# A change to a kernel

A Trainium2 kernel in raw Bass. Each change is traced through the code before it is run; then its result is given, and at the end why.

## The inputs

From the reference program:

~~~python
kernel_name = 'mk_vit_tower_d1_tok_img256_r4_f80869'
~~~

The reference program's inputs, by name, type and shape:

~~~text
x: float32 [16, 1, 224, 224]
L0_tok_W: float32 [64, 64]
L0_tok_b: float32 [64]
L0_attn_W_ih: float32 [64, 64]
L0_attn_W_hh: float32 [64, 64]
L0_attn_b_ih: float32 [64]
L0_attn_b_hh: float32 [64]
L0_ffn_gate_w: float32 [64, 16]
L0_ffn_gate_b: float32 [16]
L0_ffn_w1: float32 [16, 64, 128]
L0_ffn_b1: float32 [16, 128]
L0_ffn_w2: float32 [16, 128, 64]
L0_ffn_b2: float32 [16, 64]
L0_ffn_gamma: float32 [64]
L0_ffn_beta: float32 [64]
~~~

## The kernel

This version passes the check below. Parts that the changes do not touch are left out, as marked.

~~~python
import concourse.bass as bass
from concourse import mybir
from contextlib import ExitStack
def vit_tower_kernel(nc, x_in, tok, cell_w, cell_b, gate_w, gate_b,
                     w1, b1, w2, b2, gamma, beta, out):
    f32 = mybir.dt.float32
    f32r = mybir.dt.float32r
    i32 = mybir.dt.int32
    ALU = mybir.AluOpType
    ACT = mybir.ActivationFunctionType
    X = mybir.AxisListType.X
    D = cell_w.shape[2]
    STEPS = out.shape[0]
    P = out.shape[1]
    TILES = out.shape[2]
    TOK = P * TILES
    HALF = TOK // 2
    E = w1.shape[1]
    Q = E // 2
    F = w1.shape[2]
    K_IN = tok.shape[1] - 1
    PAIRS = (TILES + 1) // 2
    EVEN = 2 * PAIRS
    FIRST = P * PAIRS
    REST = TOK - FIRST
    W = D + 1 + E
    EPS = 1e-5
    FAR = -1.0e30
    RING = 4
    LANES = 3
    PARTS = 4
    assert 2 * D == 128 and K_IN == D and PAIRS * W <= 512 and F == 128 and FIRST <= 512 and HALF <= 512 and EVEN * D <= 512
    assert Q % RING == 0 and (STEPS - 4) % 2 == 0
    gates_dram = nc.dram_tensor("gates_dram", (STEPS, E, EVEN * P), f32)
    h2_dram = nc.dram_tensor("h2_dram", (STEPS, P, TILES, W), f32)
    ctx = ExitStack()
    with ctx:
        def sb(name, shape, dt=f32):
            return ctx.enter_context(nc.sbuf_tensor(name, shape, dt))
        def ps(name, banks):
            return ctx.enter_context(nc.psum_tensor(name, [128, 512 * banks], f32))
        def sem(name):
            return ctx.enter_context(nc.semaphore(name))
        busy = sb("busy", [128, 512], f32r)
        tokt = sb("tokt", [D, K_IN + 1])
        tokw = sb("tokw", [2 * D, W])
        tokb = sb("tokb", [P, W])
        cell = sb("cell", [2 * D, 2, D])
        rbias = sb("rbias", [2 * D, 2])
        rb = sb("rb", [2 * D, 1])
        w1f = sb("w1f", [2 * D, E, F])
        w1hi = sb("w1hi", [2 * D, E, F], f32r)
        w1lo = sb("w1lo", [2 * D, E, F], f32r)
        gw = sb("gw", [D, E])
        b1c = sb("b1c", [F, E])
        w2s = sb("w2s", [F, E, D])
        w2sum = sb("w2sum", [F, E])
        b2f = sb("b2f", [2 * D, Q])
        b2c = sb("b2c", [2 * D, Q])
        gbias = sb("gbias", [P, E])
        gam = sb("gam", [P, D])
        bet = sb("bet", [P, D])
        ident = sb("ident", [128, 128])
        rank_i = sb("rank_i", [P, E], i32)
        rank = sb("rank", [P, E])
        nhalf = sb("nhalf", [P, TILES])
        fold = sb("fold", [2 * D, W])
        cen = sb("cen", [P, TILES, D])
        sq = sb("sq", [P, LANES, TILES, D + 1])
        var = sb("var", [P, LANES, TILES])
        inv_std = sb("inv_std", [P, LANES, TILES])
        xcur = [sb(f"xcur{i}", [2 * D, FIRST]) for i in range(2)]
        h1 = [sb(f"h1_{i}", [P, TILES, W]) for i in range(2)]
        xn1 = sb("xn1", [P, TILES, D])
        state = sb("state", [2 * D, 2, FIRST])
        h2 = sb("h2", [P, TILES, W])
        x2 = sb("x2", [P, TILES, D])
        x2hl = sb("x2hl", [P, TILES, 2, D], f32r)
        xt = [sb(f"xt{i}", [2 * D, TOK], f32r) for i in range(2)]
        lg = sb("lg", [P, TILES, E])
        hit = sb("hit", [P, TILES, E])
        best = [sb(f"best{i}", [P, TILES, E]) for i in range(2)]
        tv = sb("tv", [P, 9, TILES])
        gates = sb("gates", [P, EVEN, E])
        gt = sb("gt", [2 * E, FIRST])
        spread = [sb(f"spread{i}", [2 * D, Q, TOK]) for i in range(2)]
        hexp = [sb(f"hexp{i}", [F, TOK]) for i in range(RING)]
        prod = [sb(f"prod{i}", [2 * D, TOK]) for i in range(RING)]
        acc = [sb(f"acc{i}", [2 * D, TOK]) for i in range(2)]
        h2c = sb("h2c", [P, TILES, W])
        h2b = sb("h2b", [P, TILES, D])
        yn = sb("yn", [P, TILES, D])
        yo = sb("yo", [P, TILES, D])
        pZ = [ps(f"pZ{i}", 2) for i in range(2)]
        pO = ps("pO", 2)
        pA = ps("pA", 1)
        pB = ps("pB", 1)
        class Chain:
            def __init__(self, name, stages):
                self.sem, self.stages = sem(name), stages.split()
            def wait(self, eng, step, stage):
                eng.wait_ge(self.sem, step * len(self.stages) + self.stages.index(stage) + 1)
        EMBED = Chain("embed_stage", "square var rstd")
        TURN = Chain("turn_stage", "norm turned xn1t_odd xn1t")
        STATE = Chain("state_stage", "pre hid_odd hid hid_turned h2_even h2")
        MIX = Chain("mix_stage", "square var rstd x2 hi lo turned_a turned_b xt_a xt_b")
        GATE = Chain("gate_stage", "scaled biased max1 hit1 ranked1 first1 best1 without "
                                   "max2 hit2 ranked2 first2 best2 diff exp den p1 p2 g1 g2 gates turned gt")
        CLOSE = Chain("close_stage", "turned center_a center square var rstd")
        FINISH = Chain("finish_stage", "norm gamma out")
        LAST = Chain("last_close_stage", "turned center square var rstd norm out_a out_b")
        busy_set = sem("busy_set")
        embed_loaded = sem("embed_weights_loaded")
        cell_loaded = sem("cell_weights_loaded")
        gate_loaded = sem("w1_and_gate_weights_loaded")
        experts_loaded = sem("expert_weights_loaded")
        xload = [sem(f"x_loaded_{i}") for i in range(2)]
        consts = sem("constants_set")
        rb_set = sem("rb_set")
        rank_set = sem("rank_set")
        w1_high = sem("w1_high_parts")
        w1_low = sem("w1_low_parts")
        h1_biased = sem("h1_biased")
        tokb_made = sem("embed_bias_made")
        weights_made = sem("centred_weights_made")
        h1_made = sem("h1_made")
        h1_kept = sem("h1_kept")
        h2_stored = sem("h2_stored")
        h2_loaded = sem("h2_loaded")
        h2b_set = sem("h2b_set")
        gamma_applied = sem("last_gamma_applied")
        gt_stored = sem("gates_stored")
        first_spread = sem("first_pair_spread")
        spread_in = [sem(f"spread_loaded_{i}") for i in range(PARTS)]
        w2_summed = sem("w2_summed")
        w2_centred = sem("w2_centred")
        b2_turned = sem("b2_centred_by_pe")
        b2_centred = sem("b2_centred")
        z_ready = sem("z_ready")
        h_ready = sem("h_ready")
        y_ready = sem("y_ready")
        p_ready = sem("product_ready")
        summed = sem("product_summed")
        stored = sem("out_stored")
        def halves(tensor):
            return tensor[:, :].rearrange("p (b c) -> p b c", b=2)[:, :, 0:HALF]
        def tiles_of(bank):
            return bank[0:P, 0:TILES * D].rearrange("p (i d) -> p i d", d=D)
        def wide_tiles(bank, n, base=0):
            return bank[0:P, base:base + n * W].rearrange("p (i w) -> p i w", w=W)
        some_tiles = (slice(0, TILES, 2), slice(1, TILES, 2))
        wide = (wide_tiles(pA, PAIRS), wide_tiles(pB, TILES - PAIRS))
        wide_z = [(wide_tiles(z, PAIRS), wide_tiles(z, TILES - PAIRS, 512)) for z in pZ]
        w1_parts = (slice(0, Q), slice(Q, E))
        def embedded_in(s):
            return wide_z[s - 1] if s in (1, 2) else wide
        def xn1_turned_in(s):
            return pZ[1] if s == 1 else pA
        def gates_turned_in(s):
            return pO if known(s, 1) else pB
        def over_d(ap):
            return ap.unsqueeze(2).to_broadcast([P, TILES, D])
        def over_e(ap):
            return ap.unsqueeze(2).to_broadcast([P, TILES, E])
        def over_tiles(ap, n):
            return ap.unsqueeze(1).to_broadcast([P, TILES, n])
        def known(value, bound):
            return isinstance(value, int) and value < bound
        def run(eng, body):
            body(0, 0, experts=True, gate=True, mix=True, embed=True)
            for t in range(1, STEPS - 3, 2):
                body(t, 1, experts=True, gate=True, mix=True, embed=True, close=True)
                body(t + 1, 0, experts=True, gate=True, mix=True, embed=True, close=True)
            body(STEPS - 3, 1, experts=True, gate=True, mix=True, close=True)
            body(STEPS - 2, 0, experts=True, gate=True, close=True)
            body(STEPS - 1, 1, experts=True, close=True)
        LAST_PARTS = (slice(0, PAIRS), slice(PAIRS, TILES))
        block = ctx.enter_context(nc.Block())
        embed_loads = [(gw[:, :], gate_w), (tokt[:, :], tok)]
        cell_loads = [(cell[:, :, :], cell_w), (rbias[:, :], cell_b)]
        gate_loads = [(w1f[0:D, :, :], w1), (w1f[D:2 * D, :, :], w1),
                      (gbias[:, :], gate_b.partition_broadcast(P))]
        expert_loads = [(b1c[:, :], b1), (w2s[:, :, :], w2), (b2f[:, :], b2),
                         (gam[:, :], gamma.partition_broadcast(P)), (bet[:, :], beta.partition_broadcast(P))]
        CELL_LOADED = 16 * len(cell_loads)
        GATE_LOADED = 16 * len(gate_loads)
        EXPERTS_LOADED = 16 * len(expert_loads)
        fills = [(fold[:, 0:D], -1.0 / D), (fold[:, D:D + 1], 1.0 / D),
                 (ident[:, :], 0.0), (sq[:, :, :, D:D + 1], EPS), (nhalf[:, :], -0.5), (state[:, :, :], 0.0),
                 (gates[:, :, :], 0.0)]
        FOLD_SET, EPS_SET, STATE_SET = 4, 6, 8
        RANK_SET, IDENT_SET = len(fills) + 3, len(fills) + 4
        @block.sync
        def _(sp):
            def load_x(s):
                if not known(s, 2):
                    sp.wait_ge(h1_made, s - 2 + 1)
                for k, (first, n) in enumerate(((0, FIRST), (FIRST, REST))):
                    sp.dma_start(xcur[s % 2][k * D:(k + 1) * D, 0:n],
                                 x_in[:, bass.ds(s * TOK + first, n)]).then_inc(xload[s % 2], 16)
            def keep_h2(s):
                STATE.wait(sp, s, "h2")
                sp.dma_start(h2_dram[bass.ds(s, 1), :, :, :].rearrange("s p i d -> (s p) i d"),
                             h2[:, :, :]).then_inc(h2_stored, 16)
            def fetch_h2(s):
                if not known(s, 1):
                    sp.wait_ge(h2b_set, 2 * s)
                sp.wait_ge(h2_stored, 16 * s + 16)
                sp.dma_start(h2c[:, :, :], h2_dram[bass.ds(s, 1), :, :, :].rearrange("s p i d -> (s p) i d"))\
                    .then_inc(h2_loaded, 16)
            def spread_gates(s, par):
                GATE.wait(sp, s, "gt")
                rows = gates_dram[bass.ds(s, 1), :, :].rearrange("s e (i c) -> (s e) i c", i=PAIRS)
                for k in range(2):
                    n = TILES // 2 + 1 - k
                    sp.dma_start(rows[:, 0:n, k * P:(k + 1) * P],
                                 gt[k * E:(k + 1) * E, 0:n * P].rearrange("e (i p) -> e i p", p=P))\
                        .then_inc(gt_stored, 16)
                sp.wait_ge(gt_stored, 32 * s + 32)
                if not known(s, 2):
                    sp.wait_ge(p_ready, (s - 1) * 2 * Q)
                pieces = [(part * (Q // PARTS), Q // PARTS, spread_in[part]) for part in range(PARTS)]
                if known(s, 1):
                    pieces[0:1] = [(0, 1, first_spread), (1, Q // PARTS - 1, spread_in[0])]
                for q0, n, landed in pieces:
                    for k in range(2):
                        src = gates_dram[bass.ds(s, 1), :, 0:TOK].rearrange("s (q k) n -> k s q n", k=2)[k]
                        sp.dma_start(spread[par][k * D:(k + 1) * D, q0:q0 + n, :],
                                     src[:, q0:q0 + n, :].to_broadcast([D, n, TOK])).then_inc(landed, 16)
            def store(s):
                FINISH.wait(sp, s, "out")
                sp.dma_start(out[bass.ds(s, 1), :, :, :].rearrange("s p i d -> (s p) i d"), yo[:, :, :])\
                    .then_inc(stored, 16)
            def body(t, par, experts=False, gate=False, mix=False, embed=False, close=False):
                if embed and known(t + 4, STEPS):
                    load_x(t + 4)
                if close and not known(t, 2):
                    fetch_h2(t - 2)
                if mix:
                    keep_h2(t + 2)
                if gate:
                    spread_gates(t + 1, 1 - par)
                if close and not known(t, 2):
                    store(t - 2)
                if known(STEPS - 1 - t, 1):
                    fetch_h2(t - 1)
                    fetch_h2(t)
                    store(t - 1)
            load_x(0)
            for dst, src in embed_loads:
                sp.dma_start(dst, src).then_inc(embed_loaded, 16)
            for dst, src in cell_loads:
                sp.dma_start(dst, src).then_inc(cell_loaded, 16)
            load_x(1)
            for dst, src in gate_loads:
                sp.dma_start(dst, src).then_inc(gate_loaded, 16)
            load_x(2)
            for dst, src in expert_loads:
                sp.dma_start(dst, src).then_inc(experts_loaded, 16)
            load_x(3)
            keep_h2(0)
            spread_gates(0, 0)
            keep_h2(1)
            run(sp, body)
            for stage, some in zip(("out_a", "out_b"), LAST_PARTS):
                LAST.wait(sp, 0, stage)
                sp.dma_start(out[STEPS - 1, :, some, :], yo[:, some, :]).then_inc(stored, 16)
            sp.wait_ge(stored, 16 * STEPS + 32)
        @block.gpsimd
        def _(pool):
            for k, (dst, value) in enumerate(fills[:2]):
                if k:
                    pool.wait_ge(consts, k)
                nc.gpsimd.memset(dst, value).then_inc(consts, 1)
            for k in range(2):
                pool.wait_ge(consts, 2 + k)
                rows = fold[k * D:(k + 1) * D, 0:D]
                nc.gpsimd.affine_select(out=rows, in_=rows, compare_op=ALU.not_equal, fill=1.0 - 1.0 / D,
                                        base=0, pattern=[[-1, D]], channel_multiplier=1).then_inc(consts, 1)
            for k, (dst, value) in enumerate(fills[2:]):
                pool.wait_ge(consts, FOLD_SET + k)
                nc.gpsimd.memset(dst, value).then_inc(consts, 1)
            pool.wait_ge(consts, RANK_SET - 1)
            nc.gpsimd.iota(rank_i[:, :], pattern=[[-1, E]], base=E, channel_multiplier=0).then_inc(consts, 1)
            pool.wait_ge(consts, RANK_SET)
            nc.gpsimd.affine_select(out=ident[:, :], in_=ident[:, :], compare_op=ALU.not_equal, fill=1.0,
                                    base=0, pattern=[[-1, 128]], channel_multiplier=1).then_inc(consts, 1)
            pool.wait_ge(consts, IDENT_SET)
            nc.gpsimd.memset(yo[:, :, :], 0.0).then_inc(stored, 16)
            def rstd(chain, s, lane):
                chain.wait(pool, s, "var")
                if chain is EMBED and not known(s, 1):
                    TURN.wait(pool, s - 1, "norm")
                nc.gpsimd.tensor_tensor(inv_std[:, lane, :], var[:, lane, :], nhalf[:, :], ALU.pow)\
                    .then_inc(chain.sem, 1)
            def bias_h1(s, par):
                pool.wait_ge(h1_kept, 2 * s + 2)
                nc.gpsimd.tensor_tensor(h1[par][:, :, :], h1[par][:, :, :], over_tiles(tokb[:, :], W), ALU.add)\
                    .then_inc(h1_biased, 1)
            def add_beta(s):
                pool.wait_ge(experts_loaded, EXPERTS_LOADED)
                pool.wait_ge(h2_loaded, 16 * s + 16)
                if not known(s, 1):
                    FINISH.wait(pool, s - 1, "out")
                nc.gpsimd.tensor_tensor(h2b[:, :, :], h2c[:, :, 0:D], over_tiles(bet[:, :], D), ALU.add)\
                    .then_inc(h2b_set, 1)
            def add_mean(s):
                pool.wait_ge(h2b_set, 2 * s + 1)
                nc.gpsimd.tensor_tensor(h2b[:, :, :], h2b[:, :, :], h2c[:, :, D:D + 1].to_broadcast([P, TILES, D]),
                                        ALU.add).then_inc(h2b_set, 1)
            def apply_gamma(s):
                FINISH.wait(pool, s, "norm")
                nc.gpsimd.tensor_tensor(yn[:, :, :], yn[:, :, :], over_tiles(gam[:, :], D), ALU.mult)\
                    .then_inc(FINISH.sem, 1)
            def close_out(s):
                FINISH.wait(pool, s, "gamma")
                pool.wait_ge(h2b_set, 2 * s + 2)
                pool.wait_ge(stored, 16 * s + 16)
                nc.gpsimd.tensor_tensor(yo[:, :, :], yn[:, :, :], h2b[:, :, :], ALU.add).then_inc(FINISH.sem, 1)
            def second_layer_begun(t, q):
                pool.wait_ge(y_ready, 2 * (t * Q + q) + 1)
            def last_body():
                t = STEPS - 1
                for s in (t - 2, t - 1):
                    rstd(CLOSE, s, 2)
                    add_beta(s)
                    add_mean(s)
                    apply_gamma(s)
                    close_out(s)
            def body(t, par, experts=False, gate=False, mix=False, embed=False, close=False):
                late = close and not known(t, 2)
                if known(STEPS - 1 - t, 1):
                    last_body()
                    return
                if late:
                    rstd(CLOSE, t - 2, 2)
                    second_layer_begun(t, 0)
                    add_beta(t - 2)
                    second_layer_begun(t, 1)
                    add_mean(t - 2)
                if embed:
                    if close:
                        second_layer_begun(t, 2)
                    bias_h1(t + 3, 1 - par)
                if late:
                    second_layer_begun(t, 3)
                    apply_gamma(t - 2)
                if embed:
                    rstd(EMBED, t + 3, 0)
                if late:
                    second_layer_begun(t, 4)
                    close_out(t - 2)
                if mix:
                    rstd(MIX, t + 2, 1)
            rstd(EMBED, 0, 0)
            rstd(EMBED, 1, 0)
            rstd(MIX, 0, 1)
            rstd(EMBED, 2, 0)
            rstd(MIX, 1, 1)
            run(pool, body)
            rstd(LAST, 0, 2)
        @block.scalar
        def _(act):
            def keep_h1(s, par):
                act.wait_ge(h1_made, s + 1)
                if not known(s, 2):
                    STATE.wait(act, s - 2, "h2")
                for some, fresh in zip(some_tiles, wide):
                    nc.scalar.activation(h1[par][:, some, :], fresh, ACT.Copy).then_inc(h1_kept, 1)
            def keep_xt(s, par):
                MIX.wait(act, s, "turned_b")
                if not known(s, 2):
                    act.wait_ge(summed, (s - 2) * Q + 1)
                nc.scalar.activation(xt[par][:, 0:FIRST], pA[:, 0:FIRST], ACT.Copy).then_inc(MIX.sem, 1)
                nc.scalar.activation(xt[par][:, FIRST:TOK], pB[:, 0:REST], ACT.Copy).then_inc(MIX.sem, 1)
            def square(chain, s, stage, lane, centred):
                chain.wait(act, s, stage)
                nc.scalar.activation(sq[:, lane, :, 0:D], centred, ACT.Square, scale=D ** -0.5).then_inc(chain.sem, 1)
            def square_h1(s, par):
                if known(s, 3):
                    act.wait_ge(h1_kept, 2 * s + 2)
                else:
                    act.wait_ge(h1_biased, s - 2)
                if not known(s, 1):
                    EMBED.wait(act, s - 1, "rstd")
                nc.scalar.activation(sq[:, 0, :, 0:D], h1[par][:, :, 0:D], ACT.Square, scale=D ** -0.5)\
                    .then_inc(EMBED.sem, 1)
            def close_norm(s):
                CLOSE.wait(act, s, "rstd")
                if not known(s, 1):
                    FINISH.wait(act, s - 1, "out")
                for i in range(TILES):
                    last = nc.scalar.activation(yn[:, i, :], cen[:, i, :], ACT.Copy, scale=inv_std[:, 2, i:i + 1])
                last.then_inc(FINISH.sem, 1)
            def keep_xn1t(s):
                turned = xn1_turned_in(s)
                TURN.wait(act, s, "turned")
                if not known(s, 1):
                    STATE.wait(act, s - 1, "pre")
                if known(s, 1):
                    act.wait_ge(consts, STATE_SET)
                nc.scalar.activation(state[D:2 * D, 1, 0:REST], turned[D:2 * D, 0:REST], ACT.Copy).then_inc(TURN.sem, 1)
                nc.scalar.activation(state[0:D, 0, :], turned[0:D, 0:FIRST], ACT.Copy).then_inc(TURN.sem, 1)
            def new_hidden(s):
                STATE.wait(act, s, "pre")
                nc.scalar.activation(state[0:D, 1, 0:REST], pA[0:D, 0:REST], ACT.Tanh, bias=rb[0:D, 0:1])\
                    .then_inc(STATE.sem, 1)
                nc.scalar.activation(state[D:2 * D, 0, :], pA[D:2 * D, 0:FIRST], ACT.Tanh, bias=rb[D:2 * D, 0:1])\
                    .then_inc(STATE.sem, 1)
            def high_part(s):
                MIX.wait(act, s, "x2")
                nc.scalar.activation(x2hl[:, :, 0, :], x2[:, :, :], ACT.Copy).then_inc(MIX.sem, 1)
            def exp_gap(s):
                GATE.wait(act, s, "diff")
                nc.scalar.activation(tv[:, 5, :], tv[:, 4, :], ACT.Exp).then_inc(GATE.sem, 1)
            def keep_gt(s):
                GATE.wait(act, s, "turned")
                if not known(s, 1):
                    act.wait_ge(gt_stored, 32 * s)
                nc.scalar.activation(gt[:, :], gates_turned_in(s)[0:2 * E, 0:FIRST], ACT.Copy).then_inc(GATE.sem, 1)
            def square_h2(s):
                STATE.wait(act, s, "h2")
                nc.scalar.activation(sq[:, 1, :, 0:D], h2[:, :, 0:D], ACT.Square, scale=D ** -0.5).then_inc(MIX.sem, 1)
            def w1_high_part(k):
                act.wait_ge(gate_loaded, GATE_LOADED)
                some = w1_parts[k]
                nc.scalar.activation(w1hi[:, some, :], w1f[:, some, :], ACT.Copy).then_inc(w1_high, 1)
            def relu(t, u):
                n = t * E + u
                if known(n, 1):
                    act.wait_ge(experts_loaded, EXPERTS_LOADED)
                act.wait_ge(z_ready, n + 1)
                if not known(n, RING):
                    act.wait_ge(y_ready, 2 * ((n - RING) // 2) + 2)
                nc.scalar.activation(hexp[u % RING][:, :].rearrange("p (b c) -> p b c", b=2), halves(pZ[u % 2]),
                                     ACT.Relu, bias=b1c[:, u:u + 1]).then_inc(h_ready, 1)
# ... lines 437 to 459 left out
            def last_body():
                t = STEPS - 1
                for u in range(0, 4):
                    relu(t, u)
# ... lines 464 to 470 left out
                for u in range(12, 16):
                    relu(t, u)
            def body(t, par, experts=False, gate=False, mix=False, embed=False, close=False):
                if known(t, 1):
                    first_body()
                    return
                if known(STEPS - 1 - t, 1):
                    last_body()
                    return
                relu(t, 0)
                relu(t, 1)
                if gate:
                    keep_xt(t + 1, 1 - par)
                relu(t, 2)
                relu(t, 3)
                if not known(t, 2):
                    close_norm(t - 2)
                if embed:
                    keep_h1(t + 3, 1 - par)
                relu(t, 4)
                relu(t, 5)
                if mix:
                    keep_xn1t(t + 2)
                relu(t, 6)
                if gate:
                    exp_gap(t + 1)
                relu(t, 7)
                if mix:
                    new_hidden(t + 2)
                if embed:
                    square_h1(t + 3, 1 - par)
                relu(t, 8)
                relu(t, 9)
                if gate:
                    keep_gt(t + 1)
                relu(t, 10)
                relu(t, 11)
                if mix:
                    square_h2(t + 2)
                for u in range(12, 16):
                    relu(t, u)
                if mix:
                    high_part(t + 2)
                square(CLOSE, t - 1, "center", 2, cen[:, :, :])
# ... lines 515 to 538 left out
            run(act, body)
            FINISH.wait(act, STEPS - 2, "norm")
            LAST.wait(act, 0, "turned")
            nc.scalar.activation(cen[:, :, :], tiles_of(pA), ACT.Copy).then_inc(LAST.sem, 1)
            square(LAST, 0, "center", 2, cen[:, :, :])
        @block.vector
        def _(dve):
            def norm_var(chain, s, lane):
                chain.wait(dve, s, "square")
                nc.vector.tensor_reduce(var[:, lane, :], sq[:, lane, :, :], X, ALU.add).then_inc(chain.sem, 1)
            def norm_scale(chain, s, lane, dst, centred):
                chain.wait(dve, s, "rstd")
                nc.vector.tensor_tensor(dst, centred, over_d(inv_std[:, lane, :]), ALU.mult)\
                    .then_inc(chain.sem, 1)
            def scale_h1(s, par):
                EMBED.wait(dve, s, "rstd")
                if not known(s, 1):
                    TURN.wait(dve, s - 1, "xn1t")
                nc.vector.tensor_tensor(xn1[:, :, :], h1[par][:, :, 0:D], over_d(inv_std[:, 0, :]), ALU.mult)\
                    .then_inc(TURN.sem, 1)
            def keep_h1(s, par):
                dve.wait_ge(h1_made, s + 1)
                if not known(s, 2):
                    STATE.wait(dve, s - 2, "h2")
                for some, n, fresh in zip(some_tiles, (PAIRS, TILES - PAIRS), embedded_in(s)):
                    nc.vector.tensor_tensor(h1[par][:, some, :], fresh, tokb[:, :].unsqueeze(1).to_broadcast([P, n, W]),
                                            ALU.add).then_inc(h1_kept, 1)
            def add_state(s, par):
                STATE.wait(dve, s, "hid_turned")
                if not known(s, 1):
                    dve.wait_ge(h2_stored, 16 * s)
                for some, fresh in zip(some_tiles, wide):
                    nc.vector.tensor_tensor(h2[:, some, :], fresh, h1[par][:, some, :], ALU.add).then_inc(STATE.sem, 1)
            def close_center(s):
                CLOSE.wait(dve, s, "turned")
                if not known(s, 1):
                    FINISH.wait(dve, s - 1, "norm")
                for bank, some, n in ((pA, slice(0, PAIRS), PAIRS), (pB, slice(PAIRS, TILES), TILES - PAIRS)):
                    nc.vector.tensor_reduce(cen[:, some, :], bank[0:P, 0:n * 2 * D].rearrange("p (i k d) -> p i d k", k=2, d=D),
                                            X, ALU.add).then_inc(CLOSE.sem, 1)
            def low_part(s):
                MIX.wait(dve, s, "hi")
                nc.vector.tensor_tensor(x2hl[:, :, 1, :], x2[:, :, :], x2hl[:, :, 0, :].bitcast(f32),
                                        ALU.subtract).then_inc(MIX.sem, 1)
            def w1_low_part(k):
                dve.wait_ge(w1_high, k + 1)
                some = w1_parts[k]
                nc.vector.tensor_tensor(w1lo[:, some, :], w1f[:, some, :], w1hi[:, some, :].bitcast(f32), ALU.subtract)\
                    .then_inc(w1_low, 1)
            def bias_logits(s):
                MIX.wait(dve, s, "rstd")
                nc.vector.tensor_tensor(lg[:, :, :], h2[:, :, D + 1:W], over_e(inv_std[:, 1, :]), ALU.mult)\
                    .then_inc(GATE.sem, 1)
                GATE.wait(dve, s, "scaled")
                nc.vector.tensor_tensor(lg[:, :, :], lg[:, :, :], over_tiles(gbias[:, :], E), ALU.add)\
                    .then_inc(GATE.sem, 1)
            def find(s, k):
# ... lines 596 to 600 left out
                GATE.wait(dve, s, f"hit{k + 1}")
                nc.vector.tensor_tensor(hit[:, :, :], hit[:, :, :], over_tiles(rank[:, :], E), ALU.mult)\
                    .then_inc(GATE.sem, 1)
                GATE.wait(dve, s, f"ranked{k + 1}")
# ... lines 605 to 607 left out
            def find_first(s):
                find(s, 0)
                GATE.wait(dve, s, "best1")
                nc.vector.scalar_tensor_tensor(out=lg[:, :, :], in0=best[0][:, :, :], scalar=FAR, in1=lg[:, :, :],
                                               op0=ALU.mult, op1=ALU.add).then_inc(GATE.sem, 1)
            def find_second(s):
                find(s, 1)
                nc.vector.tensor_tensor(tv[:, 4, :], tv[:, 1, :], tv[:, 0, :], ALU.subtract).then_inc(GATE.sem, 1)
# ... lines 616 to 646 left out
            def add(step, q, par):
                n = step * Q + q
                dve.wait_ge(p_ready, 2 * n + 2)
                if q == 0:
                    MIX.wait(dve, step, "xt_b")
                    sofar = xt[par][:, :].bitcast(f32)
                else:
                    dve.wait_ge(summed, n)
                    sofar = acc[par][:, :]
                nc.vector.tensor_tensor(acc[par][:, :], sofar, prod[q % RING][:, :], ALU.add).then_inc(summed, 1)
# ... lines 657 to 681 left out
            def last_body():
                t, par = STEPS - 1, (STEPS - 1) % 2
                norm_var(CLOSE, t - 2, 2)
                add(t - 1, 5, 1 - par)
# ... lines 686 to 703 left out
                product(t, 7, par)
            def body(t, par, experts=False, gate=False, mix=False, embed=False, close=False):
                g, s, a = t + 1, t + 2, t + 3
                if known(t, 1):
                    first_body()
                    return
                if known(STEPS - 1 - t, 1):
                    last_body()
                    return
                if not known(t, 2):
                    norm_var(CLOSE, t - 2, 2)
                if mix:
                    scale_h1(s, par)
                if gate:
                    bias_logits(g)
                    find_first(g)
                add(t - 1, 5, 1 - par)
                product(t, 0, par)
                add(t - 1, 6, 1 - par)
                product(t, 1, par)
                add(t - 1, 7, 1 - par)
                if gate:
                    find_second(g)
                add(t, 0, par)
                product(t, 2, par)
                if gate:
                    gate_weights(g)
                product(t, 3, par)
                if embed:
                    norm_var(EMBED, a, 0)
                add(t, 1, par)
                add(t, 2, par)
                add(t, 3, par)
                product(t, 4, par)
                if mix:
                    add_state(s, par)
                product(t, 5, par)
                if mix:
                    norm_var(MIX, s, 1)
                add(t, 4, par)
                close_center(t - 1)
                if mix:
                    norm_scale(MIX, s, 1, x2[:, :, :], h2[:, :, 0:D])
                product(t, 6, par)
                if mix:
                    low_part(s)
                product(t, 7, par)
            nc.vector.memset(busy[:, :].bitcast(f32), 0.0).then_inc(busy_set, 1)
            dve.wait_ge(weights_made, 3)
            nc.vector.tensor_copy(tokb[:, :], pA[0:P, 0:W]).then_inc(tokb_made, 1)
            dve.wait_ge(tokb_made, 1)
            keep_h1(0, 0)
            dve.wait_ge(consts, EPS_SET)
            norm_var(EMBED, 0, 0)
            dve.wait_ge(cell_loaded, CELL_LOADED)
            nc.vector.tensor_tensor(rb[:, :], rbias[:, 0:1], rbias[:, 1:2], ALU.add).then_inc(rb_set, 1)
            scale_h1(0, 0)
            dve.wait_ge(gate_loaded, GATE_LOADED)
            dve.wait_ge(consts, RANK_SET)
            nc.vector.tensor_copy(rank[:, :], rank_i[:, :]).then_inc(rank_set, 1)
            w1_low_part(0)
            keep_h1(1, 1)
            w1_low_part(1)
            norm_var(EMBED, 1, 0)
            add_state(0, 0)
            norm_var(MIX, 0, 1)
            scale_h1(1, 1)
            norm_scale(MIX, 0, 1, x2[:, :, :], h2[:, :, 0:D])
            dve.wait_ge(rank_set, 1)
            bias_logits(0)
            find_first(0)
            find_second(0)
            low_part(0)
            gate_weights(0)
            keep_h1(2, 0)
            dve.wait_ge(experts_loaded, EXPERTS_LOADED)
            nc.vector.tensor_reduce(w2sum[:, :], w2s[:, :, :], X, ALU.add).then_inc(w2_summed, 1)
            dve.wait_ge(w2_summed, 1)
            nc.vector.scalar_tensor_tensor(out=w2s[:, :, :], in0=w2sum[:, :].unsqueeze(2).to_broadcast([F, E, D]),
                                           scalar=-1.0 / D, in1=w2s[:, :, :], op0=ALU.mult, op1=ALU.add)\
                .then_inc(w2_centred, 1)
            norm_var(EMBED, 2, 0)
            add_state(1, 1)
            norm_var(MIX, 1, 1)
            scale_h1(2, 0)
            run(dve, body)
            last = STEPS - 1
            FINISH.wait(dve, last - 1, "out")
            dve.wait_ge(h2_loaded, 16 * STEPS)
            nc.vector.tensor_tensor(h2b[:, :, :], h2c[:, :, 0:D], over_tiles(bet[:, :], D), ALU.add).then_inc(h2b_set, 1)
            dve.wait_ge(h2b_set, 2 * last + 1)
            nc.vector.tensor_tensor(h2b[:, :, :], h2b[:, :, :], h2c[:, :, D:D + 1].to_broadcast([P, TILES, D]), ALU.add)\
                .then_inc(h2b_set, 1)
            norm_var(LAST, 0, 2)
            nc.vector.tensor_tensor(yn[:, :, :], cen[:, :, :], over_tiles(gam[:, :], D), ALU.mult).then_inc(gamma_applied, 1)
            dve.wait_ge(gamma_applied, 1)
            norm_scale(LAST, 0, 2, yn[:, :, :], yn[:, :, :])
            LAST.wait(dve, 0, "norm")
            dve.wait_ge(h2b_set, 2 * last + 2)
            dve.wait_ge(stored, 16 * STEPS)
            for some in LAST_PARTS:
                nc.vector.tensor_tensor(yo[:, some, :], yn[:, some, :], h2b[:, some, :], ALU.add).then_inc(LAST.sem, 1)
        @block.tensor
        def _(pe):
            def keep_busy(n):
                for _ in range(n):
                    nc.tensor.matmul(pO[:, 512:1024], busy[:, 0:128], busy[:, :], start=True, stop=True)
            pe.wait_ge(busy_set, 1)
            keep_busy(6)
            pe.wait_ge(embed_loaded, 16 * len(embed_loads))
            pe.wait_ge(consts, FOLD_SET)
            for k in range(2):
                last = nc.tensor.matmul(pA[k * D:(k + 1) * D, 0:E], fold[0:D, 0:D], gw[:, :], start=True, stop=True)
            last.then_inc(weights_made, 1)
            pe.wait_ge(weights_made, 2)
            nc.tensor.matmul(pA[0:P, 0:W], tokt[:, K_IN:K_IN + 1].to_broadcast([D, P]), fold[0:D, :],
                             start=True, stop=True)
            for k in range(2):
                last = nc.tensor.matmul(pB[k * D:(k + 1) * D, 0:W], tokt[:, 0:K_IN], fold[0:D, :],
                                        start=True, stop=True)
            last.then_inc(weights_made, 1)
            pe.wait_ge(weights_made, 4)
            pe.wait_ge(tokb_made, 1)
            def embed_in(s):
                pe.wait_ge(xload[s % 2], 32 * (s // 2) + 32)
                if known(s, 3) and not known(s, 2):
                    TURN.wait(pe, s - 1, "xn1t")
                if not known(s, 3):
                    MIX.wait(pe, s - 2, "xt_b")
                for i in range(TILES):
                    rows = slice((i % 2) * D, (i % 2 + 1) * D)
                    last = nc.tensor.matmul(embedded_in(s)[i % 2][:, i // 2, :],
                                            xcur[s % 2][rows, (i // 2) * P:(i // 2 + 1) * P], tokw[rows, :],
                                            start=True, stop=True)
                last.then_inc(h1_made, 1)
            def embed_turn(s, embed=False):
                TURN.wait(pe, s, "norm")
                if known(s, 3) and not known(s, 2):
                    STATE.wait(pe, s - 1, "h2")
                if not known(s, 3):
                    MIX.wait(pe, s - 1, "xt_b")
                if embed:
                    pe.wait_ge(h1_kept, 2 * (s + 1) + 2)
                for i in range(PAIRS):
                    n = min(2, TILES - 2 * i)
                    last = nc.tensor.transpose(xn1_turned_in(s)[0:n * D, i * P:(i + 1) * P],
                                               xn1[:, 2 * i:2 * i + n, :].rearrange("p a d -> p (a d)"),
                                               ident[0:P, 0:P])
                last.then_inc(TURN.sem, 1)
            def recur(s):
                TURN.wait(pe, s, "xn1t")
                if known(s, 2) and not known(s, 1):
                    STATE.wait(pe, s - 1, "h2")
                nc.tensor.matmul(pA[D:2 * D, 0:FIRST], cell[:, 0, :], state[:, 0, :], start=True, stop=True)
                nc.tensor.matmul(pA[0:D, 0:REST], cell[:, 1, :], state[:, 1, 0:REST], start=True, stop=True)\
                    .then_inc(STATE.sem, 1)
            def hidden_turn(s):
                STATE.wait(pe, s, "hid")
                if not known(s, 1):
                    MIX.wait(pe, s - 1, "xt_b")
                if not known(s, 2):
                    GATE.wait(pe, s - 1, "gt")
                for i in range(TILES):
                    rows = slice(D, 2 * D) if i % 2 == 0 else slice(0, D)
                    last = nc.tensor.matmul(wide[i % 2][:, i // 2, :],
                                            state[rows, i % 2, (i // 2) * P:(i // 2 + 1) * P], fold[rows, :],
                                            start=True, stop=True)
                last.then_inc(STATE.sem, 1)
            def x2_turn(s):
                MIX.wait(pe, s, "lo")
# ... lines 874 to 879 left out
                for bank, first, end in ((pA, 0, PAIRS), (pB, PAIRS, TILES)):
                    for i in range(first, end):
                        last = nc.tensor.transpose(bank[:, (i - first) * P:(i - first + 1) * P],
                                                   x2hl[:, i, :, :].bitcast(f32).rearrange("p a d -> p (a d)"),
                                                   ident[0:P, 0:P])
                    last.then_inc(MIX.sem, 1)
            def gates_turn(s, embed):
                GATE.wait(pe, s, "gates")
                if known(s, 1):
                    pe.wait_ge(b2_centred, 1)
                else:
                    MIX.wait(pe, s, "xt_b")
                if embed and not known(s, 1):
                    pe.wait_ge(h1_kept, 2 * (s + 2) + 2)
                for i in range(PAIRS):
                    last = nc.tensor.transpose(gates_turned_in(s)[0:2 * E, i * P:(i + 1) * P],
                                               gates[:, 2 * i:2 * i + 2, :].rearrange("p a e -> p (a e)"),
                                               ident[0:P, 0:P])
                last.then_inc(GATE.sem, 1)
            def first_layer(t, e, par):
                n = t * E + e
                if e == 0:
                    MIX.wait(pe, t, "xt_b")
                if known(n, 1):
                    pe.wait_ge(w1_low, 2)
                    pe.wait_ge(h1_kept, 2 * 1 + 2)
                if known(n, 2) and not known(n, 1):
                    pe.wait_ge(h1_kept, 2 * 2 + 2)
                if not known(n, 2):
                    pe.wait_ge(h_ready, n - 1)
                for b in range(2):
                    for k, w in enumerate((w1hi, w1lo)):
                        last = nc.tensor.matmul(halves(pZ[e % 2])[:, b, :], w[:, e, :],
                                                xt[par][:, b * HALF:(b + 1) * HALF], start=(k == 0), stop=(k == 1))
                last.then_inc(z_ready, 1)
            def second_layer(t, q):
                n = t * Q + q
# ... lines 917 to 921 left out
                for b in range(2):
                    if not known(n, 1):
                        pe.wait_ge(p_ready, 2 * n - 1 + b)
                    for k in range(2):
                        e = 2 * q + k
                        last = nc.tensor.matmul(halves(pO)[k * D:(k + 1) * D, b, :], w2s[:, e, :],
                                                hexp[e % RING][:, b * HALF:(b + 1) * HALF], start=True, stop=True)
                    last.then_inc(y_ready, 1)
            def sum_turn(s, par, gate=False, mix=False):
                pe.wait_ge(summed, s * Q + Q)
                if gate:
# ... lines 933 to 937 left out
                for bank, first, end in ((pA, 0, PAIRS), (pB, PAIRS, TILES)):
                    for i in range(first, end):
                        last = nc.tensor.transpose(bank[0:P, (i - first) * 2 * D:(i - first + 1) * 2 * D],
                                                   acc[par][:, i * P:(i + 1) * P], ident[:, :])
                last.then_inc(CLOSE.sem, 1)
            def last_sum_turn(s, par):
                n = s * Q + Q - 1
                pe.wait_ge(summed, n)
                CLOSE.wait(pe, s - 1, "center")
                for i in range(TILES):
                    nc.tensor.matmul(tiles_of(pA)[:, i, :], acc[par][:, i * P:(i + 1) * P], fold[:, 0:D],
                                     start=(i == 0), stop=False)
                pe.wait_ge(p_ready, 2 * n + 2)
                for i in range(TILES):
                    last = nc.tensor.matmul(tiles_of(pA)[:, i, :], prod[(Q - 1) % RING][:, i * P:(i + 1) * P],
                                            fold[:, 0:D], start=False, stop=(i == TILES - 1))
                last.then_inc(LAST.sem, 1)
            def first_layers(t, u, par):
                first_layer(t, u, par)
                first_layer(t, u + 1, par)
# ... lines 958 to 981 left out
            def last_body():
                t, par = STEPS - 1, (STEPS - 1) % 2
                for k in range(4):
                    first_layers(t, 4 * k, par)
                    if k == 1:
                        sum_turn(t - 1, 1 - par)
                    first_layers(t, 4 * k + 2, par)
                    second_layer(t, 2 * k)
                    second_layer(t, 2 * k + 1)
            def body(t, par, experts=False, gate=False, mix=False, embed=False, close=False):
                if known(t, 1):
                    first_body()
                    return
                if known(STEPS - 1 - t, 1):
                    last_body()
                    return
                first_layers(t, 0, par)
                if gate:
                    x2_turn(t + 1)
                first_layers(t, 2, par)
                second_layer(t, 0)
                if embed:
                    embed_in(t + 3)
                second_layer(t, 1)
                first_layers(t, 4, par)
                if mix:
                    embed_turn(t + 2, embed)
                first_layers(t, 6, par)
                second_layer(t, 2)
                if mix:
                    recur(t + 2)
                second_layer(t, 3)
                first_layers(t, 8, par)
                if gate:
                    gates_turn(t + 1, embed)
                first_layers(t, 10, par)
                second_layer(t, 4)
                if mix:
                    hidden_turn(t + 2)
                second_layer(t, 5)
                first_layers(t, 12, par)
                sum_turn(t - 1, 1 - par, gate, mix)
                first_layers(t, 14, par)
                second_layer(t, 6)
                second_layer(t, 7)
# ... lines 1027 to 1041 left out
            for k in range(2):
                rows = slice(k * D, (k + 1) * D)
                last = nc.tensor.matmul(pO[rows, 0:Q], fold[rows, 0:D], b2f[rows, :], start=True, stop=True)
            last.then_inc(b2_turned, 1)
            keep_busy(3)
            x2_turn(0)
# ... lines 1048 to 1051 left out
            run(pe, body)
            last_sum_turn(STEPS - 1, (STEPS - 1) % 2)
def kernel(**inputs):
    import numpy as np
# ... lines 1056 to 1064 left out
    def a(name):
        return np.asarray(inputs["L0_" + name])
# ... lines 1067 to 1070 left out
    arrays = {
        "x_in": x, "tok": np.concatenate([a("tok_W"), a("tok_b")[:, None]], 1),
        "cell_w": np.stack([np.concatenate([w_ih, w_hh]), np.concatenate([w_hh, w_ih])], 1),
        "cell_b": np.tile(np.stack([a("attn_b_ih"), a("attn_b_hh")], 1), (2, 1)),
# ... lines 1075 to 1078 left out
    arrays = {k: np.ascontiguousarray(v) for k, v in arrays.items()}
    nc = bacc.Bacc("TRN2", target_bir_lowering=False, num_devices=1)
    args = [nc.dram_tensor(k, v.shape, mb.dt.from_np(v.dtype), kind="ExternalInput").ap() for k, v in arrays.items()]
    out = nc.dram_tensor("out", (steps, p, tiles, d), mb.dt.float32, kind="ExternalOutput").ap()
# ... lines 1083 to 1086 left out
~~~

## The check

Each version is built for the chip and then run in the instruction-level simulator with its race detector on. The run must end, and the outputs must be finite and agree with the reference within bounds. A version can fail by a data race, a semaphore race, a deadlock, NaN or inf, wrong values, a read of memory that it has not written, or a refusal by the build. The simulator fills memory that was never written with NaN and refuses most reads of bytes that still belong to an earlier tile.

## Change 1, to the kernel above

~~~diff
--- before.py
+++ after.py
@@ -87,7 +87,7 @@
         hexp = [sb(f"hexp{i}", [F, TOK]) for i in range(RING)]
         prod = [sb(f"prod{i}", [2 * D, TOK]) for i in range(RING)]
         acc = [sb(f"acc{i}", [2 * D, TOK]) for i in range(2)]
-        h2c = sb("h2c", [P, TILES, W])
+        h2c = [sb(f"h2c{i}", [P, TILES, W]) for i in range(2)]
         h2b = sb("h2b", [P, TILES, D])
         yn = sb("yn", [P, TILES, D])
         yo = sb("yo", [P, TILES, D])
@@ -203,12 +203,16 @@
                 sp.dma_start(h2_dram[bass.ds(s, 1), :, :, :].rearrange("s p i d -> (s p) i d"),
                              h2[:, :, :]).then_inc(h2_stored, 16)
             def fetch_h2(s):
-                if not known(s, 1):
-                    sp.wait_ge(h2b_set, 2 * s)
+                if not known(s, 2):
+                    sp.wait_ge(h2b_set, 2 * (s - 1))
                 sp.wait_ge(h2_stored, 16 * s + 16)
-                sp.dma_start(h2c[:, :, :], h2_dram[bass.ds(s, 1), :, :, :].rearrange("s p i d -> (s p) i d"))\
+                sp.dma_start(h2c[s % 2][:, :, :], h2_dram[bass.ds(s, 1), :, :, :].rearrange("s p i d -> (s p) i d"))\
                     .then_inc(h2_loaded, 16)
-            def spread_gates(s, par):
+            def store(s):
+                FINISH.wait(sp, s, "out")
+                sp.dma_start(out[bass.ds(s, 1), :, :, :].rearrange("s p i d -> (s p) i d"), yo[:, :, :])\
+                    .then_inc(stored, 16)
+            def spread_gates(s, par, late=False):
                 GATE.wait(sp, s, "gt")
                 rows = gates_dram[bass.ds(s, 1), :, :].rearrange("s e (i c) -> (s e) i c", i=PAIRS)
                 for k in range(2):
@@ -216,6 +220,8 @@
                     sp.dma_start(rows[:, 0:n, k * P:(k + 1) * P],
                                  gt[k * E:(k + 1) * E, 0:n * P].rearrange("e (i p) -> e i p", p=P))\
                         .then_inc(gt_stored, 16)
+                if late:
+                    store(s - 3)
                 sp.wait_ge(gt_stored, 32 * s + 32)
                 if not known(s, 2):
                     sp.wait_ge(p_ready, (s - 1) * 2 * Q)
@@ -227,23 +233,17 @@
                         src = gates_dram[bass.ds(s, 1), :, 0:TOK].rearrange("s (q k) n -> k s q n", k=2)[k]
                         sp.dma_start(spread[par][k * D:(k + 1) * D, q0:q0 + n, :],
                                      src[:, q0:q0 + n, :].to_broadcast([D, n, TOK])).then_inc(landed, 16)
-            def store(s):
-                FINISH.wait(sp, s, "out")
-                sp.dma_start(out[bass.ds(s, 1), :, :, :].rearrange("s p i d -> (s p) i d"), yo[:, :, :])\
-                    .then_inc(stored, 16)
             def body(t, par, experts=False, gate=False, mix=False, embed=False, close=False):
                 if embed and known(t + 4, STEPS):
                     load_x(t + 4)
-                if close and not known(t, 2):
-                    fetch_h2(t - 2)
+                if close:
+                    fetch_h2(t - 1)
                 if mix:
                     keep_h2(t + 2)
                 if gate:
-                    spread_gates(t + 1, 1 - par)
-                if close and not known(t, 2):
+                    spread_gates(t + 1, 1 - par, close and not known(t, 2))
+                if known(STEPS - 1 - t, 1):
                     store(t - 2)
-                if known(STEPS - 1 - t, 1):
-                    fetch_h2(t - 1)
                     fetch_h2(t)
                     store(t - 1)
             load_x(0)
@@ -302,11 +302,11 @@
                 pool.wait_ge(h2_loaded, 16 * s + 16)
                 if not known(s, 1):
                     FINISH.wait(pool, s - 1, "out")
-                nc.gpsimd.tensor_tensor(h2b[:, :, :], h2c[:, :, 0:D], over_tiles(bet[:, :], D), ALU.add)\
+                nc.gpsimd.tensor_tensor(h2b[:, :, :], h2c[s % 2][:, :, 0:D], over_tiles(bet[:, :], D), ALU.add)\
                     .then_inc(h2b_set, 1)
             def add_mean(s):
                 pool.wait_ge(h2b_set, 2 * s + 1)
-                nc.gpsimd.tensor_tensor(h2b[:, :, :], h2b[:, :, :], h2c[:, :, D:D + 1].to_broadcast([P, TILES, D]),
+                nc.gpsimd.tensor_tensor(h2b[:, :, :], h2b[:, :, :], h2c[s % 2][:, :, D:D + 1].to_broadcast([P, TILES, D]),
                                         ALU.add).then_inc(h2b_set, 1)
             def apply_gamma(s):
                 FINISH.wait(pool, s, "norm")
@@ -790,9 +790,9 @@
             last = STEPS - 1
             FINISH.wait(dve, last - 1, "out")
             dve.wait_ge(h2_loaded, 16 * STEPS)
-            nc.vector.tensor_tensor(h2b[:, :, :], h2c[:, :, 0:D], over_tiles(bet[:, :], D), ALU.add).then_inc(h2b_set, 1)
+            nc.vector.tensor_tensor(h2b[:, :, :], h2c[last % 2][:, :, 0:D], over_tiles(bet[:, :], D), ALU.add).then_inc(h2b_set, 1)
             dve.wait_ge(h2b_set, 2 * last + 1)
-            nc.vector.tensor_tensor(h2b[:, :, :], h2b[:, :, :], h2c[:, :, D:D + 1].to_broadcast([P, TILES, D]), ALU.add)\
+            nc.vector.tensor_tensor(h2b[:, :, :], h2b[:, :, :], h2c[last % 2][:, :, D:D + 1].to_broadcast([P, TILES, D]), ALU.add)\
                 .then_inc(h2b_set, 1)
             norm_var(LAST, 0, 2)
             nc.vector.tensor_tensor(yn[:, :, :], cen[:, :, :], over_tiles(gam[:, :], D), ALU.mult).then_inc(gamma_applied, 1)
~~~

### Trace

1. Hunks, in order.
 - `h2c` becomes two SBUF tensors, `h2c0` and `h2c1`.
 - `fetch_h2(s)` now waits `h2b_set >= 2*(s-1)` for s >= 2 instead of `2*s` for s >= 1. It writes `h2c[s % 2]` and still increments the single `h2_loaded` by 16.
 - `store` moves above `spread_gates`, which gains `late` and calls `store(s - 3)` between the `gt_stored` increments and their wait.
 - SP `body`: `fetch_h2(t - 1)` for every closing body, t = 1 included. `store(t - 2)` runs inside `spread_gates`, or directly in the last body.
 - Pool `add_beta` and `add_mean` read `h2c[s % 2]`.
 - The vector tail reads `h2c[last % 2]`.

2. Space and operands. The growth is TILES x W x 4 bytes, on all partitions: W = 64 + 1 + E, EVEN*D <= 512 gives TILES <= 8, and E = 16 (the relus run to u = 15), so at most 8*81*4 = 2592 bytes on each. The full total needs TOK, which is not printed. Each indexed operand keeps the old shape, dtype and memory. `h2c[s % 2]` is indexed by a Python int because `run` uses `range`. Legal.

3. Which fetches happen? Bodies t = 1 .. STEPS-1 all have `close=True`, so `fetch_h2(t-1)` covers s = 0 .. STEPS-2, and the last body adds `fetch_h2(STEPS-1)`. Every s is fetched once, in increasing order. Total on `h2_loaded` is 16*STEPS, matching `dve.wait_ge(h2_loaded, 16 * STEPS)`.

4. Is the DRAM source written? `fetch_h2(s)` keeps `sp.wait_ge(h2_stored, 16 * s + 16)`. Could a later keep fill that count? `add_state(s+1)` waits `h2_stored >= 16*(s+1)` before writing `h2`, and `keep_h2(s+1)` waits for STATE h2 of s+1. Keeps are therefore serialized, and the count identifies keep s. At t = 1, `fetch_h2(0)` needs `keep_h2(0)`, issued before `run`. Closed.

5. Is a slot overwritten while Pool reads it? Fetch s overwrites the data of s-2. Its wait `2*(s-1)` is the value after `add_mean(s-2)`, the second of two increments for that step. s = 2: wait 2, after both reads of `h2c[0]` for step 0. s = 3: wait 4, after both reads for step 1. `add_beta(s-2)` finishes first because `add_mean` waits `2*(s-2)+1`. For last = STEPS-1: wait 2*(STEPS-2), after `add_mean(STEPS-3)`, same parity. The buffer hand-over is ordered.

6. Does the moved store deadlock? In body t, `spread_gates(t+1, ..., late)` calls `store(t-2)`, which waits FINISH out of t-2. Pool reaches `close_out(t-2)` in its body t after `second_layer_begun(t, 4)`. That body's expert work uses `spread[par]` filled by the preceding body's `spread_gates(t)`, not the pieces delayed behind this store. `close_out(t-2)` waits `stored >= 16*(t-2)+16`: 16 from Pool's memset plus stores 0 .. t-3, of which t-3 was issued in body t-1. For t = 2 that is 16, the memset alone. No cycle is visible in the printed lines; parts of `product` and `second_layer` are left out.

7. Last body, t = STEPS-1. SP does fetch(t-1), which needs `add_mean(t-3)` from body t-1. It then does store(t-2), fetch(t), which needs `add_mean(t-2)`, and store(t-1). Pool's `last_body` does s = t-2 from data fetched in body t-1, then s = t-1 from this body's first fetch; `close_out(t-1)` waits for store(t-2). Progress exists. The final `stored` count is 16 + 16*(STEPS-1) + 32 = 16*STEPS + 32, equal to the final wait.

8. Can two fetches be in flight on `h2_loaded`? Previously fetch s waited for `add_mean(s-1)`, and `add_beta(s-1)` had waited `h2_loaded >= 16*s`. Every earlier fetch had thus landed before the next was issued. Now fetch s+1 waits only `h2b_set >= 2*s`, i.e. `add_mean(s-1)`, whose chain proves `h2_loaded >= 16*s`: fetches 0 .. s-1, not fetch s.
 By hand: fetch 0 is issued at t = 1 with no `h2b_set` wait. Fetch 1 is issued at t = 2, also with none, since `known(1, 2)`. Pool's first read waits `h2_loaded >= 16` in its body 2. Fetch 1 needs only keep 1 and earlier SP work.

9. Does another SP wait between the two fetches prove fetch s landed? Between fetch 0 and fetch 1, SP runs `keep_h2(3)` (STATE h2 of 3), `spread_gates(2)` (GATE gt of 2, `gt_stored` 96, `p_ready` 2*Q = 16) and `load_x(6)` if in range (`h1_made` 5). None of the printed producers of these waits on `h2_loaded`; Pool consumes fetch 0 only at body 2's `add_beta(0)`, and the vector engine waits on it only in the tail.
 Middle trip, s = 5: fetch 5 in body 6, fetch 6 in body 7. Waits between: `store(4)` inside `spread_gates(7)`, proving `h2_loaded >= 80`, i.e. fetches 0 .. 4; fetch 6's own wait 10 proves `add_mean(4)`, the same 80. Fetch 5's completion would need 96, which `add_beta(5)` in Pool body 7 awaits. Still unproved.
 Final trip: fetch(STEPS-1) waits only `add_mean(STEPS-3)`; `store(STEPS-3)` adds nothing more. Fetch(STEPS-2) may be outstanding.

10. Can queue order rescue it? Both fetches are issued from SP. The Trainium skill's page "DMA: Bandwidth & Descriptors" states that completion is not FIFO per issuing engine, that a semaphore counts up to 16 independently finishing engines, and that two DMAs in flight on one semaphore can satisfy the first one's wait with the second's increments. It asks for one semaphore per in-flight slot. So `pool.wait_ge(h2_loaded, 16 * s + 16)` can be met partly by fetch s+1's increments while part of `h2c[s % 2]` is unlanded.
 By contrast, x loads already use `xload[s % 2]`, one semaphore per slot.

11. Weighing. Slot reuse, source availability, store counts and last-body progress close. What remains is that fetch s and s+1 share `h2_loaded` with no completion order, from the first pair on, and Pool's `16*s + 16` wait can be met by different increments. The missing order holds whatever the usual timing is; the stale read of `h2c` that might follow is only possible, since fetch s normally lands a body earlier. The expected first report is therefore the ambiguous semaphore wait, with the data race behind it. The doubt left is whether the detector credits two DMAs on one queue with an order.

Verdict before the run: it fails with a semaphore race (chance of passing: 14 in 100).

### Result

The version failed with a semaphore race.

~~~text
SemaphoreRace: Pool (I-830) waits for semaphore $126 h2_loaded >= 240, which can be met by SP (I-418) (incremented it to 240) and also by SP (I-423) (incremented it to 256): on hardware the wait may pass after either.
~~~

## Trying a fix

Steps 8 to 10 found this. The message's 240 is `add_beta(14)`'s wait; I-418 is fetch 14, and I-423, reaching 256, is fetch 15. Their spacing fits the last body, so STEPS is likely 16, step 9's final trip. Each slot needs its own semaphore and count.

~~~diff
--- before.py
+++ after.py
@@ -127,5 +127,5 @@
         h1_kept = sem("h1_kept")
         h2_stored = sem("h2_stored")
-        h2_loaded = sem("h2_loaded")
+        h2_loaded = [sem(f"h2_loaded_{i}") for i in range(2)]
         h2b_set = sem("h2b_set")
         gamma_applied = sem("last_gamma_applied")
@@ -208,5 +208,5 @@
                 sp.wait_ge(h2_stored, 16 * s + 16)
                 sp.dma_start(h2c[s % 2][:, :, :], h2_dram[bass.ds(s, 1), :, :, :].rearrange("s p i d -> (s p) i d"))\
-                    .then_inc(h2_loaded, 16)
+                    .then_inc(h2_loaded[s % 2], 16)
             def store(s):
                 FINISH.wait(sp, s, "out")
@@ -300,5 +300,5 @@
             def add_beta(s):
                 pool.wait_ge(experts_loaded, EXPERTS_LOADED)
-                pool.wait_ge(h2_loaded, 16 * s + 16)
+                pool.wait_ge(h2_loaded[s % 2], 16 * (s // 2) + 16)
                 if not known(s, 1):
                     FINISH.wait(pool, s - 1, "out")
@@ -790,5 +790,5 @@
             last = STEPS - 1
             FINISH.wait(dve, last - 1, "out")
-            dve.wait_ge(h2_loaded, 16 * STEPS)
+            dve.wait_ge(h2_loaded[last % 2], 16 * (last // 2) + 16)
             nc.vector.tensor_tensor(h2b[:, :, :], h2c[last % 2][:, :, 0:D], over_tiles(bet[:, :], D), ALU.add).then_inc(h2b_set, 1)
             dve.wait_ge(h2b_set, 2 * last + 1)
~~~

Fetch s becomes the (s // 2 + 1)th increment of its slot's semaphore. Fetch s + 2, the next on it, waits `h2b_set >= 2 * (s + 1)`, which follows `add_beta(s)`'s wait, so no later increment can meet that wait. The vector tail counts its own slot alike. One more semaphore is needed, and no SBUF is added. The remaining risks are a use of `h2_loaded` in left-out lines and a second fault behind the first; both look small. Chance of passing: 93 in 100.

The patched version passed the check.

The run confirms that a semaphore and a count for each slot remove the reported race and that no second fault shows in the check; the patched version was not run on a chip. The patch cures the fault: the reads in `add_beta` and in the vector tail now wait for their own slot's fetches. Both slots and the looser guard stay, at the price of one semaphore. No other printed place needs mending.

## Why change 1 failed

The rule that decides the case is that a DMA's 16 counts come from engines that finish independently, so two DMAs in flight on one semaphore can fill the first one's wait between them. It comes from the page "DMA: Bandwidth & Descriptors".

Before the change the guard `sp.wait_ge(h2b_set, 2 * s)` protected these lines: it held each fetch until `add_mean` of the step before, whose chain had already waited for that step's fetch.

On a chip the data can be stale: the page reports stale partitions from this sharing in one test program on trn2. This kernel on a chip: not run.

The trace in hindsight. The trace's verdict was right. Steps 8 to 10 decided it.

Step 11's "fetch s normally lands a body earlier" does not hold for the final pair, which has no such gap. The last body issues `fetch_h2(t - 1)`, then `store(t - 2)`, then `fetch_h2(t)`, and Pool reads step t-1 in that same body.

"From the first pair on" in step 11 is not shown by the result: the message names the wait of one late pair. Step 9 lists the `gt_stored` wait between fetches 0 and 1 without testing what that later DMA's completion proves, and leaves it out of the middle trip, so "Still unproved" is not established there.

The result settles the doubt about same-queue credit for the named pair. Step 6's absence of deadlock rested partly on left-out `product` and `second_layer`; the patched version, which keeps the moved store, ran to its end.

To carry over. When a DMA destination is split into two slots and the reuse wait is loosened by one step, check whether two loads can now be in flight on one semaphore, especially in the last body where both are issued close together. If the second load is ordered neither after the wait for the first nor after the first load's completion, give each slot its own semaphore or restore that order.
